# A change to a kernel

A Trainium2 kernel in raw Bass. Each change is traced through the code before it is run; then its result is given, and at the end why.

## The inputs

From the reference program:

~~~python
kernel_name = 'mk_recurrent_d2_jaxref_r8_e2d2df'
~~~

The reference program's inputs, by name, type and shape:

~~~text
L0_attn_x: float32 [2, 2048, 128]
L0_attn_Wq: float32 [128, 128]
L0_attn_bq: float32 [128]
L0_attn_Wk: float32 [128, 128]
L0_attn_bk: float32 [128]
L0_attn_Wv: float32 [128, 128]
L0_attn_bv: float32 [128]
L0_attn_Wo: float32 [128, 128]
L0_attn_bo: float32 [128]
L0_attn_rw: float32 [16, 8, 64]
L0_ffn_Wg: float32 [128, 8]
L0_ffn_W1: float32 [8, 128, 256]
L0_ffn_b1: float32 [8, 256]
L0_ffn_W2: float32 [8, 256, 128]
L0_ffn_b2: float32 [8, 128]
L1_attn_rope_cos: float32 [508, 4]
L1_attn_rope_sin: float32 [508, 4]
L1_attn_wq: float32 [128, 128]
L1_attn_wk: float32 [128, 128]
L1_attn_wv: float32 [128, 128]
L1_attn_wo: float32 [128, 128]
L1_attn_q_norm_w: float32 [8]
L1_attn_k_norm_w: float32 [8]
L1_ffn_Wg: float32 [128, 8]
L1_ffn_bg: float32 [8]
L1_ffn_W1: float32 [8, 128, 512]
L1_ffn_W2: float32 [8, 512, 128]
~~~

## The kernel

This version passes the check below. Parts that the changes do not touch are left out, as marked.

~~~python
from contextlib import ExitStack
import concourse.bass as bass
from concourse import mybir
F32 = mybir.dt.float32
BF16 = mybir.dt.bfloat16
ALU = mybir.AluOpType
ACT = mybir.ActivationFunctionType
X_AXIS = mybir.AxisListType.X
P = 128
BATCH, SEQ, D = 2, 2048, 128
TOK = BATCH * SEQ
TILES = TOK // P
CHUNK = 512
CHUNKS = TOK // CHUNK
TPC = CHUNK // P
HEADS = 16
DK = D // HEADS
PAIRS = HEADS // 2
FEAT = 64
EXPERTS = 8
LN_EPS = 1e-5
EPS = 1e-6
PARTS = 3
# ... lines 24 to 29 stand in the diff
    pass
class Step:
    def __init__(self, turn, per_turn, number):
        self.turn, self.per_turn, self.number = turn, per_turn, number
    def __add__(self, n):
        return Step(self.turn, self.per_turn, self.number + n)
    def at(self, each, more):
        constant = self.number * each + more
        return constant if self.turn is None else self.turn * (self.per_turn * each) + constant
def bc(ap, shape):
# ... lines 40 to 46 stand in the diff
                for semaphore in taken:
                    pool.sem_clear(semaphore)
# ... lines 49 to 55 stand in the diff
    with ExitStack() as ctx:
        cleared = stage_semaphores(k, ctx, "consts_")("cleared")
        block = ctx.enter_context(nc.Block())
        @block.gpsimd
        def _(pool):
            pool.memset(k.ident[:, :], 0.0).then_inc(cleared, 1)
# ... lines 62 to 74 stand in the diff
            n += 2
            for part in range(PARTS):
                pool.affine_select(out=k.expert_rows[:, :, :], in_=k.expert_rows[:, :, :],
                                   compare_op=ALU.not_equal, fill=1.0, base=-EXPERTS * part,
                                   pattern=[[-1, EXPERTS], [0, P]], channel_multiplier=1).then_inc(cleared, 1)
                n += 1
                pool.wait_ge(cleared, n)
            for group in range(4):
                head = group % 2
                cols = k.sum_parity[:, 9 * head:9 * head + 9]
                pool.affine_select(out=cols, in_=cols, compare_op=ALU.not_equal, fill=1.0, base=-32 * group,
                                   pattern=[[-1, 9]], channel_multiplier=1).then_inc(cleared, 1)
                n += 1
                pool.wait_ge(cleared, n)
            pool.memset(k.pair_mask[0:FEAT, 0:DK], 1.0).then_inc(cleared, 1)
            pool.wait_ge(cleared, n + 1)
            pool.memset(k.pair_mask[FEAT:P, DK:2 * DK], 1.0).then_inc(cleared, 1)
# ... lines 92 to 104 stand in the diff
        summed, centred, squared, varred, rooted, scaled, normed, turned, evacuated = (
            sem(n) for n in ("summed", "centred", "squared", "varred", "rooted", "scaled", "normed",
                             "turned", "evacuated"))
        block = ctx.enter_context(nc.Block())
        if x_dram is not None:
            x_tiles = x_dram.rearrange("b (t p) d -> p (b t) d", p=P)
            @block.sync
            def _(sp):
                for g in range(GROUPS):
                    sp.dma_start(x[:, g * GT:(g + 1) * GT, :], x_tiles[:, g * GT:(g + 1) * GT, :]).then_inc(x_in[g], 16)
                k.load_weights(sp)
        def tiles(g):
            return slice(g * GT, (g + 1) * GT)
        @block.vector
        def _(dve):
            def centre(g):
                if x_dram is not None:
                    dve.wait_ge(x_in[g], 16)
                nc.vector.tensor_reduce(total[:, tiles(g)], x[:, tiles(g), :], X_AXIS, ALU.add).then_inc(summed, 1)
                dve.wait_ge(summed, 2 * g + 1)
                nc.vector.tensor_scalar(mean[:, tiles(g)], total[:, tiles(g)], 1.0 / D, None, ALU.mult).then_inc(summed, 1)
                dve.wait_ge(summed, 2 * g + 2)
                nc.vector.tensor_tensor(xc[:, tiles(g), :], x[:, tiles(g), :],
                                        bc(mean[:, tiles(g)].unsqueeze(2), [P, GT, D]), ALU.subtract).then_inc(centred, 1)
            def variance(g):
                dve.wait_ge(squared, g + 1)
                nc.vector.tensor_reduce(total[:, tiles(g)], sq[:, tiles(g), :], X_AXIS, ALU.add).then_inc(varred, 1)
                dve.wait_ge(varred, 2 * g + 1)
                nc.vector.tensor_scalar(var[:, tiles(g)], total[:, tiles(g)], 1.0 / D, LN_EPS, ALU.mult, ALU.add).then_inc(varred, 1)
                dve.wait_ge(rooted, g + 1)
                nc.vector.reciprocal(rstd[:, tiles(g)], root[:, tiles(g)]).then_inc(scaled, 1)
# ... lines 136 to 141 left out
        def _(pool):
            for g in range(GROUPS):
                pool.wait_ge(scaled, g + 1)
                nc.gpsimd.tensor_tensor(sq[:, tiles(g), :], xc[:, tiles(g), :],
                                        bc(rstd[:, tiles(g)].unsqueeze(2), [P, GT, D]), ALU.mult).then_inc(normed, 1)
        @block.scalar
        def _(act):
            def square(g):
                act.wait_ge(centred, g + 1)
                nc.scalar.activation(sq[:, tiles(g), :], xc[:, tiles(g), :], ACT.Square).then_inc(squared, 1)
            square(0)
            for g in range(GROUPS):
                if g + 1 < GROUPS:
                    square(g + 1)
                act.wait_ge(varred, 2 * g + 2)
                nc.scalar.activation(root[:, tiles(g)], var[:, tiles(g)], ACT.Sqrt).then_inc(rooted, 1)
            for c in range(CHUNKS):
                act.wait_ge(turned, c + 1)
                nc.scalar.activation(xnT[:, c * CHUNK:(c + 1) * CHUNK], bank[:, c % 8, :], ACT.Copy).then_inc(evacuated, 1)
        @block.tensor
        def _(pe):
            for c in range(CHUNKS):
                pe.wait_ge(normed, c // 2 + 1)
                for t in range(TPC):
                    mm = nc.tensor.transpose(bank[:, c % 8, t * P:(t + 1) * P], sq[:, c * TPC + t, :], k.ident[:, :])
                mm.then_inc(turned, 1)
def linear_attention(k, w, sT):
    nc = k.nc
    xnT, bank = k.xnT, k.bank
    FR = 8
    with ExitStack() as ctx:
        sem = stage_semaphores(k, ctx, "la_")
        sb = lambda name, shape: ctx.enter_context(nc.sbuf_tensor(f"la_{name}", shape, F32))
# ... lines 175 to 185 left out
            sem(n) for n in ("cleared", "q_ready", "k_ready", "v_ready", "q_out", "k_out", "v_out", "feat_ready",
                             "feat_out", "feat_used", "kv_out", "kvT_ready", "weights_out",
                             "den_step", "out_ready", "s_ready", "s_out"))
        block = ctx.enter_context(nc.Block())
        CB = CHUNKS // BATCH
        NF = 2 * TPC * CB
        Q_BANK, K_BANK, V_BANK, F_BANK, KV_BANK, T_BANK = 0, 1, 2, 3, 5, 7
        NUM_BANK, DEN_BANK, S_BANK = (0, 2), (1, 7), 5
# ... lines 194 to 196 left out
        def _(pool):
            pool.memset(v[:, :, :, :], 0.0).then_inc(cleared, 1)
            pool.wait_ge(cleared, 1)
            pool.memset(v[:, :, :, 2 * DK:2 * DK + 1], 1.0).then_inc(cleared, 1)
            pool.memset(num_w[:, :, :], 0.0).then_inc(cleared, 1)
            pool.memset(den_w[:, :, :], 0.0).then_inc(cleared, 1)
# ... lines 203 to 285 left out
        def _(act):
            k.wait_weights(act)
            for b in range(BATCH):
                for c in range(CB):
                    n = CB * b + c
                    act.wait_ge(q_ready, n + 1)
                    nc.scalar.activation(qT[:, n * CHUNK:(n + 1) * CHUNK], bank[:, Q_BANK, :], ACT.Identity,
                                         bias=w.bq[:, :]).then_inc(q_out, 1)
                    act.wait_ge(k_ready, n + 1)
                    nc.scalar.activation(kT[:, n * CHUNK:(n + 1) * CHUNK], bank[:, K_BANK, :], ACT.Identity,
                                         bias=w.bk[:, :]).then_inc(k_out, 1)
                act.wait_ge(feat_used, 2 * NF * b + NF)
                nc.scalar.activation(kvT[:, :, :], bank[:, KV_BANK:KV_BANK + 2, 0:P], ACT.Copy).then_inc(kv_out, 1)
                for c in range(CB):
                    n = CB * b + c
                    act.wait_ge(s_ready, n + 1)
                    nc.scalar.activation(sT[:, n * CHUNK:(n + 1) * CHUNK], bank[:, S_BANK + n % 2, :], ACT.Identity,
                                         bias=w.bo[:, :]).then_inc(s_out, 1)
# ... lines 304 to 345 left out
def gates(k, tag, Wg, gT, gTf, bg=None, top=2):
    nc = k.nc
    bank, xnT = k.bank, k.xnT
    with ExitStack() as ctx:
        sem = stage_semaphores(k, ctx, f"{tag}_")
        sb = lambda name, shape, dt=F32: ctx.enter_context(nc.sbuf_tensor(f"{tag}_{name}", shape, dt))
        p = sb("probs", [P, TILES, EXPERTS])
        left = sb("left", [P, TILES, EXPERTS])
        hot = sb("hot", [P, TILES, EXPERTS])
        mask = sb("mask", [P, TILES, EXPERTS])
        one = sb("one", [P, TILES])
        col = sb("col", [P, EXPERTS])
        parts = sb("parts", [P, TILES, PARTS * EXPERTS], BF16)
        scored, stepped, exped, exp_ready, sum_ready, sum_done, gates_ready, turned, taken = (
            sem(n) for n in ("scored", "stepped", "exped", "exp_ready", "sum_ready", "sum_done", "gates_ready",
                             "turned", "taken"))
        block = ctx.enter_context(nc.Block())
        wide = [P, TILES, EXPERTS]
        LOGIT, SUM, TURN = 0, 1, 2
        per = 1024 // P
        @block.tensor
        def _(pe):
            k.wait_late(pe)
            for t in range(TILES):
                mm = nc.tensor.matmul(bank[:, LOGIT, t * EXPERTS:(t + 1) * EXPERTS], xnT[:, t * P:(t + 1) * P], Wg[:, :],
                                      start=True, stop=True)
            mm.then_inc(scored, 1)
            if top == 1:
                pe.wait_ge(sum_ready, 1)
                nc.tensor.matmul(bank[:, SUM, 0:EXPERTS], k.ones[:, :], col[:, :], start=True, stop=True).then_inc(sum_done, 1)
            pe.wait_ge(gates_ready, 1)
            for t in range(TILES):
                out = bank[:, TURN + t // per, :].bitcast(BF16)[0:PARTS * EXPERTS, (t % per) * P:(t % per + 1) * P]
                mm = nc.tensor.transpose(out, parts[:, t, :], k.identb[:, :])
                if t % per == per - 1:
                    mm.then_inc(turned, 1)
        @block.scalar
        def _(act):
            act.wait_ge(exp_ready, 1)
            nc.scalar.activation(p[:, :, :], left[:, :, :], ACT.Exp).then_inc(exped, 1)
            for n in range(TILES // per):
                act.wait_ge(turned, n + 1)
                src = bank[:, TURN + n, :].bitcast(BF16)[0:PARTS * EXPERTS, :]
                nc.scalar.activation(gT[:, n * per * P:(n + 1) * per * P], src, ACT.Copy).then_inc(taken, 1)
                if gTf is not None:
                    nc.scalar.activation(gTf[:, n * per * P:(n + 1) * per * P], src, ACT.Copy).then_inc(taken, 1)
        @block.vector
        def _(dve):
            n = 0
            def step(ins):
                nonlocal n
                ins.then_inc(stepped, 1)
                n += 1
                dve.wait_ge(stepped, n)
            tt, ts, red = nc.vector.tensor_tensor, nc.vector.tensor_scalar, nc.vector.tensor_reduce
            spread = lambda a: bc(a.unsqueeze(2), wide)
            k.wait_late(dve)
            dve.wait_ge(scored, 1)
# ... lines 404 to 408 left out
            tt(left[:, :, :], logits, spread(one[:, :]), ALU.subtract).then_inc(exp_ready, 1)
            dve.wait_ge(exped, 1)
# ... lines 411 to 427 left out
            if top == 1:
                red(col[:, :], p[:, :, :].rearrange("p t e -> p e t"), X_AXIS, ALU.add).then_inc(sum_ready, 1)
                dve.wait_ge(sum_done, 1)
                step(ts(col[:, :], bank[:, SUM, 0:EXPERTS], EPS, None, ALU.add))
                step(nc.vector.reciprocal(col[:, :], col[:, :]))
                step(tt(p[:, :, :], p[:, :, :], bc(col[:, :].unsqueeze(1), wide), ALU.mult))
                step(ts(p[:, :, :], p[:, :, :], float(TOK), None, ALU.mult))
            part = lambda i: parts[:, :, i * EXPERTS:(i + 1) * EXPERTS]
            step(nc.vector.tensor_copy(part(0), p[:, :, :]))
# ... lines 437 to 442 stand in the diff
    HB = hidden // P
    K = EXPERTS * HB
    R = 4
    with ExitStack() as ctx:
        sem = stage_semaphores(k, ctx, f"{tag}_")
        sb = lambda name, shape, dt=F32: ctx.enter_context(nc.sbuf_tensor(f"{tag}_{name}", shape, dt))
        gs = sb("gate", [P, 2, CHUNK])
        hs = sb("hidden", [P, R, CHUNK])
        hg = sb("gated", [P, R, CHUNK])
        g_ready, g_out, h_ready, h_out, hg_out, hg_used, y_out = (
            sem(n) for n in ("g_ready", "g_out", "h_ready", "h_out", "hg_out", "hg_used", "y_out"))
        block = ctx.enter_context(nc.Block())
        G_BANK, H_BANK, Y_BANK = (1, 2), (3, 4, 5, 7), 6
# ... lines 456 to 458 left out
        def _(pe):
            k.wait_late(pe)
            with pe.Fori(0, CHUNKS, 1) as i:
                x_in = xnT[:, bass.ds(i * CHUNK, CHUNK)]
                def second(n):
                    if n == 0:
                        pe.wait_ge(y_out, i + Y_FREE)
# ... lines 466 to 469 left out
                    mm = nc.tensor.matmul(bank[:, Y_BANK, :], W2[:, n, :], hg[:, n % R, :],
                                          start=(n == 0 and b2 is None), stop=(n == K - 1))
                    mm.then_inc(hg_used, 1)
                for n in range(K):
                    e, hb = n // HB, n % HB
                    if hb == 0:
                        pe.wait_ge(g_out, i * EXPERTS + (e - 1 + G_FREE))
                    pe.wait_ge(h_out, i * K + (n - R + 1 + H_FREE))
                    nc.tensor.matmul(bank[:, H_BANK[n % R], :], W1[:, n * P:(n + 1) * P], x_in,
                                     start=True, stop=True).then_inc(h_ready, 1)
# ... lines 480 to 487 left out
        def _(act):
            k.wait_late(act)
            act.sem_inc(g_out, G_FREE)
            act.sem_inc(h_out, H_FREE)
            act.sem_inc(y_out, Y_FREE)
            with act.Fori(0, CHUNKS, 1) as i:
                for n in range(K):
# ... lines 495 to 501 left out
                    if b1 is None:
                        ins = nc.scalar.activation(hs[:, n % R, :], bank[:, H_BANK[n % R], :], ACT.Relu)
                    else:
                        ins = nc.scalar.activation(hs[:, n % R, :], bank[:, H_BANK[n % R], :], ACT.Relu, bias=b1[:, n:n + 1])
# ... lines 506 to 509 left out
        def _(dve):
            dve.sem_inc(hg_out, HG_FREE)
            with dve.Fori(0, CHUNKS, 1) as i:
                for n in range(K):
                    e = n // HB
                    dve.wait_ge(g_out, i * EXPERTS + (e + 1 + G_FREE))
                    dve.wait_ge(h_out, i * K + (n + 1 + H_FREE))
                    dve.wait_ge(hg_used, i * K + (n - R + 1 + USED_FREE))
                    nc.vector.tensor_tensor(hg[:, n % R, :], hs[:, n % R, :], gs[:, e % 2, :], ALU.mult).then_inc(hg_out, 1)
        @block.gpsimd
        def _(pool):
            pool.sem_inc(hg_used, USED_FREE)
def add_gated(k, sT, gT):
    nc = k.nc
    bank = k.bank
    with ExitStack() as ctx:
        sem = stage_semaphores(k, ctx, "add_")
        product, turned, added = sem("product"), sem("turned"), sem("added")
        block = ctx.enter_context(nc.Block())
        @block.vector
        def _(dve):
            for c in range(CHUNKS + 1):
                if c < CHUNKS:
                    at = slice(c * CHUNK, (c + 1) * CHUNK)
                    nc.vector.tensor_tensor(sT[:, at], sT[:, at], gT[:, at], ALU.mult).then_inc(product, 1)
                if c:
                    dve.wait_ge(turned, c)
                    x = k.x[:, (c - 1) * TPC:c * TPC, :].rearrange("p t d -> p (t d)")
                    nc.vector.tensor_tensor(x, x, bank[:, (c - 1) % 8, :], ALU.add).then_inc(added, 1)
        @block.tensor
        def _(pe):
            for c in range(CHUNKS):
                pe.wait_ge(product, c + 1)
                for t in range(TPC):
                    at = (c * TPC + t) * P
                    mm = nc.tensor.transpose(bank[:, c % 8, t * P:(t + 1) * P], sT[:, at:at + P], k.ident[:, :])
                mm.then_inc(turned, 1)
# ... lines 547 to 551 left out
    bank, xnT = k.bank, k.xnT
    NG = SEQ // CHUNK
    with ExitStack() as ctx:
        sem = stage_semaphores(k, ctx, f"op{b}_")
        sb = lambda name, shape, dt=F32: ctx.enter_context(nc.sbuf_tensor(f"op{b}_{name}", shape, dt))
# ... lines 557 to 560 left out
        total, root, rstd = (st[:, i] for i in range(3))
# ... lines 562 to 564 left out
            sem(n) for n in ("cleared", "projected", "squared", "stat", "rooted", "scaled", "weighted", "roped",
                             "cast1", "left1", "cast2", "split_ready", "v_out", "turned", "taken_a", "taken_d"))
        block = ctx.enter_context(nc.Block())
        proj = bank[:, 0:TPC, :]
        qk_psum = [proj[:, :, i * D:(i + 1) * D].rearrange("p t (h e) -> p t h e", e=DK) for i in range(2)]
        flat = lambda t, i: t[:, i].rearrange("p t h e -> p (t h) e")
# ... lines 571 to 703 left out
def softmax_attention(k, b, QT, KT, V, attn):
    nc = k.nc
    bank = k.bank
# ... lines 707 to 710 left out
    R = 3
    PR = 8
    S_BANK, M_BANK, O_BANK, T_BANK = 0, 3, 6, 7
    AHEAD = 20
    SHIFTS_AFTER = 6
    with ExitStack() as ctx:
        sem = stage_semaphores(k, ctx, f"at{b}_")
        sb = lambda name, shape, dt=F32: ctx.enter_context(nc.sbuf_tensor(f"at{b}_{name}", shape, dt))
# ... lines 719 to 721 left out
        probs = sb("probs", [P, PR, CHUNK])
        tops = sb("tops", [P, 2, 2 * TPC, QC])
        neg = sb("neg", [P, 2 * TPC])
        left = sb("left", [P, 2, 2 * TPC])
# ... lines 726 to 730 left out
            sem(n) for n in ("cleared", "copy_allowed", "q_loaded", "k_loaded", "v_loaded", "m_ready", "m_out", "neg_ready",
                             "shift_step", "shift_ready", "shiftT_ready", "shift_in", "s_ready", "p_ready", "p_used",
                             "sums_out", "turned", "inv_ready", "attn_out", "pair_done"))
        block = ctx.enter_context(nc.Block())
# ... lines 735 to 737 left out
        ahead.turn = None
# ... lines 739 to 767 left out
            def load(pair, par):
                before_copy()
                chosen = lambda t, rows: t[rows, bass.ds(pair.at(1, 0), 1), :].rearrange("p a t -> p (a t)")
                nc.gpsimd.tensor_copy(queries[par][:, :], chosen(QT, slice(0, P))).then_inc(q_loaded, 1)
                pool.wait_ge(q_loaded, pair.at(1, 1))
                for h in range(2):
                    rows = slice(h * HEAD_ROWS, (h + 1) * HEAD_ROWS)
                    before_copy()
                    nc.gpsimd.tensor_copy(keys[par][h][rows, :], chosen(KT, rows)).then_inc(k_loaded, 1)
                    pool.wait_ge(k_loaded, pair.at(2, h + 1))
                before_copy()
                for h in range(2):
                    src = V[:, :, bass.ds(pair.at(2 * DK, h * DK), DK)]
                    nc.gpsimd.tensor_copy(values[par][:, :, h, 0:DK], src).then_inc(v_loaded, 1)
# ... lines 782 to 814 left out
        def _(pe):
# ... lines 816 to 858 left out
            def pair_steps(pair, chunk, par, final):
                for c in range(QC):
# ... lines 861 to 893 left out
                    for t in range(TPC):
                        mm = nc.tensor.matmul(bank[:, T_BANK, 256 + 18 * t:256 + 18 * (t + 1)], sumsT[:, t * P:(t + 1) * P],
# ... lines 896 to 903 left out
        def _(act):
            def take_shifts(m, par, c):
                act.wait_ge(shiftT_ready, m.at(1, 1))
                for h in range(2):
                    rows = slice(h * HEAD_ROWS + SHIFT, h * HEAD_ROWS + SHIFT + PARTS)
                    nc.scalar.activation(queries[par][rows, c * CHUNK:(c + 1) * CHUNK],
                                         bank[rows, T_BANK, 0:CHUNK // 2].bitcast(BF16), ACT.Copy).then_inc(shift_in, 1)
            def exponential(n, s):
# ... lines 912 to 914 left out
                nc.scalar.activation(probs[:, s % PR, :], bank[:, S_BANK + s % R, :], ACT.Exp).then_inc(p_ready, 1)
# ... lines 916 to 918 left out
            def pair_steps(pair, chunk, par, final):
                for c in range(QC):
# ... lines 921 to 929 left out
                    nc.scalar.activation(sumsT[:, :], bank[:, O_BANK, :], ACT.Copy).then_inc(sums_out, 1)
            turns(act, pair_steps)
        @block.vector
        def _(dve):
            TAKEN = AHEAD + G
            def maxima(m, of):
# ... lines 936 to 939 left out
                if of[-1] == S - 1:
# ... lines 941 to 943 left out
                    nc.vector.tensor_reduce(neg[:, :], tops[:, m.number % 2], X_AXIS, ALU.max, negate=True).then_inc(neg_ready, 1)
            maxima(Step(None, 0, 0), range(S))
            maxima(Step(None, 0, 1), range(TAKEN))
            def pair_steps(pair, chunk, par, final):
                for c in range(QC):
# ... lines 949 to 951 left out
                    if not (final and c >= QC - 2):
                        maxima(two_on(n), range(TAKEN))
                    dve.wait_ge(turned, n.at(1, 1))
                    sums = bank[:, T_BANK, 256:256 + 18 * TPC].rearrange("p (t h e) -> p t h e", h=2, e=DK + 1)
                    nc.vector.reciprocal(inv[:, :].rearrange("p (t h) -> p t h", h=2), sums[:, :, :, DK]).then_inc(inv_ready, 1)
                    dve.wait_ge(inv_ready, n.at(1, 1))
                    to = attn[:, c * TPC:(c + 1) * TPC, bass.ds(pair.at(2 * DK, 0), 2 * DK)]
                    nc.vector.tensor_tensor(to.rearrange("p t (h e) -> p t h e", h=2), sums[:, :, :, 0:DK],
# ... lines 960 to 966 stand in the diff
    with ExitStack() as ctx:
        sem = stage_semaphores(k, ctx, f"fin{b}_")
# ... lines 969 to 1012 stand in the diff
                sp.wait_ge(added, c + 1)
                t0 = (b * NG + c) * TPC
                sp.dma_start(out_tiles[:, t0:t0 + TPC, :], k.x[:, t0:t0 + TPC, :]).then_inc(stored, 16)
            sp.wait_ge(stored, 16 * NG)
def build(nc, a, out):
    with ExitStack() as whole:
        def sb(ctx, name, shape, dt=F32):
            return ctx.enter_context(nc.sbuf_tensor(name, shape, dt))
        k, w = Core(), Core()
        k.nc = nc
        k.whole = whole
        k.bank = whole.enter_context(nc.psum_tensor("bank", [P, 8, CHUNK], F32))
        k.x = sb(whole, "x", [P, TILES, D])
        k.xnT = sb(whole, "xnT", [P, TOK])
        k.ident = sb(whole, "ident", [P, P])
        k.identb = sb(whole, "identb", [P, P], BF16)
        k.ones = sb(whole, "ones", [P, P])
        k.expert_rows = sb(whole, "expert_rows", [PARTS * EXPERTS, EXPERTS, P], BF16)
        k.sum_parity = sb(whole, "sum_parity", [P, 18])
        k.pair_mask = sb(whole, "pair_mask", [P, 2 * DK])
        k.weight_rank = sb(whole, "weight_rank", [P, EXPERTS])
        w.wqkv = sb(whole, "wqkv", [P, 3 * D])
        w.woT = sb(whole, "woT", [P, D])
        w.norm_w = sb(whole, "norm_w", [P, 2, DK])
        w.cos = sb(whole, "cos", [P, TPC, DK // 2])
        w.sin = sb(whole, "sin", [P, TPC, DK // 2])
        w.Wg1 = sb(whole, "Wg1", [P, EXPERTS])
# ... lines 1040 to 1046 stand in the diff
        W11 = sb(second, "W11", [P, EXPERTS * hidden1])
        W21 = sb(second, "W21", [P, n1, D])
        first = ExitStack()
        w.Wq, w.Wk, w.Wv = (sb(first, n, [P, D]) for n in ("Wq", "Wk", "Wv"))
        w.Wo = sb(first, "Wo", [P, 2, D])
        w.rw = sb(first, "rw", [P, HEADS * FEAT])
        w.bq, w.bk, w.bo = (sb(first, n, [P, 1]) for n in ("bq", "bk", "bo"))
        w.bv = sb(first, "bv", [P, D])
        Wg0 = sb(first, "Wg0", [P, EXPERTS])
        W10 = sb(first, "W10", [P, EXPERTS * hidden0])
        W20 = sb(first, "W20", [P, n0, D])
        b10 = sb(first, "b10", [P, n0])
        b20 = sb(first, "b20", [PARTS * EXPERTS, D])
        sT = sb(first, "sT", [P, TOK])
        column = lambda v: v.rearrange("(p o) -> p o", o=1)
        spread = lambda v: v.rearrange("(o n) -> o n", o=1).partition_broadcast(P)
# ... lines 1063 to 1068 left out
        late_loads = [(Wg0[:, :], a["L0_ffn_Wg"]),
                      (W10[:, :].rearrange("p (e h) -> p e h", e=EXPERTS), a["L0_ffn_W1"].rearrange("e d h -> d e h")),
                      (W20[:, :, :], a["L0_ffn_W2"].rearrange("e (b p) d -> p (e b) d", p=P)),
                      (b10[:, :], a["L0_ffn_b1T"])]
        late_loads += [(b20[EXPERTS * i:EXPERTS * (i + 1), :], a["L0_ffn_b2"]) for i in range(PARTS)]
        late_loads += [(w.Wg1[:, :], a["L1_ffn_Wg"]), (w.bg1[:, :], spread(a["L1_ffn_bg"])),
                       (w.wqkv[:, 0:D], a["L1_attn_wqT"]), (w.wqkv[:, D:2 * D], a["L1_attn_wkT"]),
                       (w.wqkv[:, 2 * D:3 * D], a["L1_attn_wvT"]), (w.woT[:, :], a["L1_attn_woT"]),
                       (w.norm_w[:, 0, :], spread(a["L1_attn_q_norm_w"])), (w.norm_w[:, 1, :], spread(a["L1_attn_k_norm_w"])),
                       (W11[:, :].rearrange("p (e h) -> p e h", e=EXPERTS), a["L1_ffn_W1"].rearrange("e d h -> d e h")),
                       (W21[:, :, :], a["L1_ffn_W2"].rearrange("e (b p) d -> p (e b) d", p=P))]
        lead = TPC * P - ROPE
        for r, name in ((w.cos, "L1_attn_rope_cos"), (w.sin, "L1_attn_rope_sin")):
            late_loads += [(r[lead:P, 0, :], a[name][0:P - lead, :]),
                           (r[:, 1:TPC, :], a[name][P - lead:ROPE, :].rearrange("(t p) f -> p t f", p=P))]
# ... lines 1084 to 1089 stand in the diff
        k.wait_weights = lambda eng: eng.wait_ge(early, 16 * len(early_loads))
        k.wait_late = lambda eng: eng.wait_ge(late, 16 * len(late_loads))
        k.clear = [(w.rw[:, :], 0.0), (w.Wo[:, :, :], 0.0), (w.cos[:, :, :], 1.0), (w.sin[:, :, :], 0.0)]
        constants(k)
        normalise(k, "ln0", a["L0_attn_x"])
        linear_attention(k, w, sT)
        with ExitStack() as ctx:
# ... lines 1097 to 1110 stand in the diff
                QT = sb(ctx, f"QT{b}", [P, PAIRS, SEQ], BF16)
                KT = sb(ctx, f"KT{b}", [P, PAIRS, SEQ], BF16)
                V = sb(ctx, f"V{b}", [P, SEQ // P, D])
# ... lines 1114 to 1120 stand in the diff
    import concourse.bacc as _bacc
    from concourse import mybir as _mybir
    from concourse.bass_utils import run_bass_kernel_spmd as _run
    nc = _bacc.Bacc("TRN2", target_bir_lowering=False, num_devices=1)
    arrays, args = {}, {}
    for name, a in inputs.items():
        a = _np.asarray(a)
        if name in _TURNED:
# ... lines 1129 to 1134 left out
    out = nc.dram_tensor("out_dram", (BATCH, SEQ, D), F32, kind="ExternalOutput").ap()
# ... lines 1136 to 1138 left out
~~~

## The check

Each version is built for the chip and then run in the instruction-level simulator with its race detector on. The run must end, and the outputs must be finite and agree with the reference within bounds. A version can fail by a data race, a semaphore race, a deadlock, NaN or inf, wrong values, a read of memory that it has not written, or a refusal by the build. The simulator fills memory that was never written with NaN and refuses most reads of bytes that still belong to an earlier tile.

## Change 1, to the kernel above

~~~diff
--- before.py
+++ after.py
@@ -24,6 +24,8 @@
 GROUPS = 4
 GT = TILES // GROUPS
 ROPE = 508
+SLOT_TILES = TILES + EXPERTS - 1
+SLOTS = SLOT_TILES * P
 HEAD_ROWS = 64
 SHIFT = 32
 class Core:
@@ -40,7 +42,9 @@
     return ap.to_broadcast(shape)
 def stage_semaphores(k, ctx, stage):
     nc, taken = k.nc, []
-    def clear():
+    def clear(failed, *_):
+        if failed:
+            return
         with nc.Block() as block:
             @block.gpsimd
             def _(pool):
@@ -49,7 +53,7 @@
     def sem(name):
         taken.append(ctx.enter_context(nc.semaphore(stage + name)))
         return taken[-1]
-    ctx.callback(clear)
+    ctx.push(clear)
     return sem
 def constants(k):
     nc = k.nc
@@ -62,13 +66,19 @@
             pool.memset(k.identb[:, :], 0.0).then_inc(cleared, 1)
             pool.memset(k.expert_rows[:, :, :], 0.0).then_inc(cleared, 1)
             pool.memset(k.ones[:, :], 1.0)
+            pool.memset(k.before[:, :], 1.0).then_inc(cleared, 1)
+            pool.memset(k.zeros[:, :], 0.0).then_inc(k.zeros_ready, 1)
+            pool.iota(k.number[:, :], [[1, SLOT_TILES]], allow_small_or_imprecise_dtypes=True)
+            pool.iota(k.tile_start[:, :], [[P, TILES]], allow_small_or_imprecise_dtypes=True)
             for ap, value in k.clear:
                 pool.memset(ap, value)
             pool.memset(k.sum_parity[:, :], 0.0).then_inc(cleared, 1)
             pool.memset(k.pair_mask[:, :], 0.0).then_inc(cleared, 1)
             pool.memset(k.weight_rank[:, :], 0.0).then_inc(cleared, 1)
-            n = 6
+            n = 7
             pool.wait_ge(cleared, n)
+            pool.affine_select(out=k.before[:, :], in_=k.before[:, :], compare_op=ALU.is_ge, fill=0.0, base=-1,
+                               pattern=[[1, P]], channel_multiplier=-1)
             for m in (k.ident, k.identb):
                 pool.affine_select(out=m[:, :], in_=m[:, :], compare_op=ALU.not_equal, fill=1.0, base=0,
                                    pattern=[[-1, P]], channel_multiplier=1).then_inc(cleared, 1)
@@ -92,13 +102,13 @@
             pool.wait_ge(cleared, n + 2)
             for e in range(EXPERTS):
                 pool.memset(k.weight_rank[:, e:e + 1], float(EXPERTS - e))
-def normalise(k, tag, x_dram=None):
+def normalise(k, tag, x_dram=None, rows=None):
     nc = k.nc
     x, xnT, bank = k.x, k.xnT, k.bank
     with ExitStack() as ctx:
         sem = stage_semaphores(k, ctx, f"{tag}_")
         xc = ctx.enter_context(nc.sbuf_tensor(f"{tag}_centred", [P, TILES, D], F32))
-        sq = ctx.enter_context(nc.sbuf_tensor(f"{tag}_squares", [P, TILES, D], F32))
+        sq = rows if rows is not None else ctx.enter_context(nc.sbuf_tensor(f"{tag}_squares", [P, TILES, D], F32))
         st = ctx.enter_context(nc.sbuf_tensor(f"{tag}_stats", [P, 5, TILES], F32))
         total, mean, var, root, rstd = (st[:, i, :] for i in range(5))
         x_in = [sem(f"x_in{g}") for g in range(GROUPS)]
@@ -437,6 +447,226 @@
             step(tt(left[:, :, :], p[:, :, :], part(0), ALU.subtract))
             step(nc.vector.tensor_copy(part(1), left[:, :, :]))
             tt(part(2), left[:, :, :], part(1), ALU.subtract).then_inc(gates_ready, 1)
+def route(k, tag, Wg, bg, rows, r, sorted_dram):
+    nc = k.nc
+    bank, xnT = k.bank, k.xnT
+    with ExitStack() as ctx:
+        sem = stage_semaphores(k, ctx, f"{tag}_")
+        sb = lambda name, shape, dt=F32: ctx.enter_context(nc.sbuf_tensor(f"{tag}_{name}", shape, dt))
+        p = sb("probs", [P, TILES, EXPERTS])
+        left = sb("left", [P, TILES, EXPERTS])
+        hot = sb("hot", [P, TILES, EXPERTS])
+        counts = [sb(f"counts{i}", [P, TILES, EXPERTS]) for i in range(2)]
+        over = sb("over", [P, EXPERTS, TILES])
+        upto = sb("upto", [P, EXPERTS, EXPERTS])
+        tiles = sb("tiles", [P, 3, EXPERTS])
+        past = sb("past", [P, SLOT_TILES, EXPERTS])
+        at = sb("at", [P, SLOT_TILES])
+        one = sb("one", [P, TILES])
+        col = sb("col", [P, EXPERTS])
+        scored, stepped, exped, exp_ready, sum_ready, sum_done, hot_ready, counted, slot_ready, scattered = (
+            sem(n) for n in ("scored", "stepped", "exped", "exp_ready", "sum_ready", "sum_done", "hot_ready",
+                             "counted", "slot_ready", "scattered"))
+        block = ctx.enter_context(nc.Block())
+        wide = [P, TILES, EXPERTS]
+        LOGIT, SUM, WITHIN, TOTAL = 0, 1, 2, 3
+        NW = TILES * EXPERTS
+        @block.tensor
+        def _(pe):
+            for t in range(TILES):
+                mm = nc.tensor.matmul(bank[:, LOGIT, t * EXPERTS:(t + 1) * EXPERTS], xnT[:, t * P:(t + 1) * P], Wg[:, :],
+                                      start=True, stop=True)
+            mm.then_inc(scored, 1)
+            pe.wait_ge(hot_ready, 1)
+            flat = hot[:, :, :].rearrange("p t e -> p (t e)")
+            nc.tensor.matmul(bank[:, WITHIN, 0:NW], k.before[:, :], flat, start=True, stop=True)
+            nc.tensor.matmul(bank[:, TOTAL, 0:NW], k.ones[:, :], flat, start=True, stop=True).then_inc(counted, 1)
+            pe.wait_ge(sum_ready, 1)
+            nc.tensor.matmul(bank[:, SUM, 0:EXPERTS], k.ones[:, :], col[:, :], start=True, stop=True).then_inc(sum_done, 1)
+        @block.scalar
+        def _(act):
+            act.wait_ge(exp_ready, 1)
+            nc.scalar.activation(p[:, :, :], left[:, :, :], ACT.Exp).then_inc(exped, 1)
+        @block.gpsimd
+        def _(pool):
+            pool.wait_ge(k.zeros_stored, 16 * 8)
+            pool.wait_ge(slot_ready, 1)
+            for t in range(TILES):
+                pool.indirect_dma_start(sorted_dram, bass.IndirectOffsetOnAxis(ap=r.slot[:, t:t + 1], axis=0),
+                                        rows[:, t, :], None).then_inc(scattered, 16)
+            pool.wait_ge(scattered, 16 * TILES)
+        @block.vector
+        def _(dve):
+            n = 0
+            def step(ins):
+                nonlocal n
+                ins.then_inc(stepped, 1)
+                n += 1
+                dve.wait_ge(stepped, n)
+            tt, ts, red, cp = nc.vector.tensor_tensor, nc.vector.tensor_scalar, nc.vector.tensor_reduce, nc.vector.tensor_copy
+            spread = lambda a: bc(a.unsqueeze(2), wide)
+            in_bank = lambda i: bank[:, i, 0:NW].rearrange("p (t e) -> p t e", e=EXPERTS)
+            number = k.number[:, 0:EXPERTS]
+            tt(upto[:, :, :], bc(number.unsqueeze(2), [P, EXPERTS, EXPERTS]), bc(number.unsqueeze(1), [P, EXPERTS, EXPERTS]), ALU.is_ge)
+            dve.wait_ge(scored, 1)
+            step(tt(p[:, :, :], in_bank(LOGIT), bc(bg[:, :].unsqueeze(1), wide), ALU.add))
+            step(red(one[:, :], p[:, :, :], X_AXIS, ALU.max))
+            tt(left[:, :, :], p[:, :, :], spread(one[:, :]), ALU.subtract).then_inc(exp_ready, 1)
+            dve.wait_ge(exped, 1)
+            step(red(one[:, :], p[:, :, :], X_AXIS, ALU.add))
+            step(nc.vector.reciprocal(one[:, :], one[:, :]))
+            step(tt(p[:, :, :], p[:, :, :], spread(one[:, :]), ALU.mult))
+            step(red(one[:, :], p[:, :, :], X_AXIS, ALU.max))
+            step(tt(hot[:, :, :], p[:, :, :], spread(one[:, :]), ALU.is_equal))
+            step(tt(hot[:, :, :], hot[:, :, :], bc(k.weight_rank[:, :].unsqueeze(1), wide), ALU.mult))
+            step(red(one[:, :], hot[:, :, :], X_AXIS, ALU.max))
+            tt(hot[:, :, :], hot[:, :, :], spread(one[:, :]), ALU.is_equal).then_inc(hot_ready, 1)
+            dve.wait_ge(counted, 1)
+            step(cp(counts[0][:, :, :], in_bank(TOTAL)))
+            i, d = 0, 1
+            while d < TILES:
+                cp(counts[1 - i][:, 0:d, :], counts[i][:, 0:d, :])
+                step(tt(counts[1 - i][:, d:TILES, :], counts[i][:, d:TILES, :], counts[i][:, 0:TILES - d, :], ALU.add))
+                i, d = 1 - i, 2 * d
+            total = counts[i][:, TILES - 1, :]
+            mine, end, start = (tiles[:, j, :] for j in range(3))
+            step(tt(over[:, :, :], bc(total.unsqueeze(2), [P, EXPERTS, TILES]), bc(k.tile_start[:, :].unsqueeze(1), [P, EXPERTS, TILES]), ALU.is_gt))
+            step(red(mine, over[:, :, :], X_AXIS, ALU.add))
+            step(tt(upto[:, :, :], upto[:, :, :], bc(mine.unsqueeze(1), [P, EXPERTS, EXPERTS]), ALU.mult))
+            step(red(end, upto[:, :, :], X_AXIS, ALU.add))
+            step(tt(start, end, mine, ALU.subtract))
+            step(ts(start, start, float(P), None, ALU.mult))
+            step(tt(left[:, :, :], counts[i][:, :, :], bc(start.unsqueeze(1), wide), ALU.add))
+            step(tt(left[:, :, :], left[:, :, :], in_bank(TOTAL), ALU.subtract))
+            step(tt(left[:, :, :], left[:, :, :], in_bank(WITHIN), ALU.add))
+            step(tt(left[:, :, :], left[:, :, :], hot[:, :, :], ALU.mult))
+            step(red(one[:, :], left[:, :, :], X_AXIS, ALU.add))
+            cp(r.slot[:, :], one[:, :]).then_inc(slot_ready, 1)
+            step(tt(past[:, :, :], bc(k.number[:, :].unsqueeze(2), [P, SLOT_TILES, EXPERTS]), bc(end.unsqueeze(1), [P, SLOT_TILES, EXPERTS]), ALU.is_ge))
+            step(red(at[:, :], past[:, :, :], X_AXIS, ALU.add))
+            step(ts(at[:, :], at[:, :], float(EXPERTS - 1), float(r.hidden), ALU.min, ALU.mult))
+            cp(r.weight_at[:, :], at[:, :])
+            step(tt(p[:, :, :], p[:, :, :], hot[:, :, :], ALU.mult))
+            red(col[:, :], p[:, :, :].rearrange("p t e -> p e t"), X_AXIS, ALU.add).then_inc(sum_ready, 1)
+            dve.wait_ge(sum_done, 1)
+            step(ts(col[:, :], bank[:, SUM, 0:EXPERTS], EPS, None, ALU.add))
+            step(nc.vector.reciprocal(col[:, :], col[:, :]))
+            step(tt(p[:, :, :], p[:, :, :], bc(col[:, :].unsqueeze(1), wide), ALU.mult))
+            step(ts(p[:, :, :], p[:, :, :], float(TOK), None, ALU.mult))
+            red(r.gate[:, :], p[:, :, :], X_AXIS, ALU.add)
+def sorted_experts(k, tag, W1, W2, r, rows, sorted_dram, made_dram):
+    nc = k.nc
+    bank = k.bank
+    HB = r.hidden // P
+    GROUP_OF = 13
+    NG = SLOT_TILES // GROUP_OF
+    assert NG * GROUP_OF == SLOT_TILES
+    with ExitStack() as ctx:
+        sem = stage_semaphores(k, ctx, f"{tag}_")
+        sb = lambda name, shape, dt=F32: ctx.enter_context(nc.sbuf_tensor(f"{tag}_{name}", shape, dt))
+        slots = sb("slots", [P, SLOT_TILES, D])
+        slotsT = sb("slotsT", [P, SLOTS])
+        xT = sb("xT", [P, P])
+        h = sb("h", [P, r.hidden])
+        hT = sb("hT", [P, r.hidden])
+        x_in = [sem(f"x_in{g}") for g in range(NG)]
+        (x_turned, xT_out, x_ready, h_ready, h_out, h_turned, hT_out, y_ready, y_out, y_stored, gathered,
+         scaled) = (sem(n) for n in ("x_turned", "xT_out", "x_ready", "h_ready", "h_out", "h_turned", "hT_out", "y_ready",
+                                     "y_out", "y_stored", "gathered", "scaled"))
+        x_allowed = sem("x_allowed")
+        block = ctx.enter_context(nc.Block())
+        H_BANK, HT_BANK, Y_BANK = 0, 1, 2
+        NT = -(-SLOT_TILES // TPC)
+        T_BANKS = 4
+        dram_tiles = lambda d, g: d[g * GROUP_OF * P:(g + 1) * GROUP_OF * P, :].rearrange("(j p) d -> p j d", p=P)
+        group = lambda g: slots[:, g * GROUP_OF:(g + 1) * GROUP_OF, :]
+        in_bank = lambda n: min(TPC, SLOT_TILES - n * TPC)
+        @block.sync
+        def _(sp):
+            for g in range(NG):
+                sp.dma_start(group(g), dram_tiles(sorted_dram, g)).then_inc(x_in[g], 16)
+            for g in range(NG):
+                sp.wait_ge(y_out, (g + 1) * GROUP_OF)
+                sp.dma_start(dram_tiles(made_dram, g), group(g)).then_inc(y_stored, 16)
+        @block.tensor
+        def _(pe):
+            for n in range(NT):
+                if n >= T_BANKS:
+                    pe.wait_ge(xT_out, n - T_BANKS + 1)
+                pe.wait_ge(x_in[min(n * TPC + in_bank(n) - 1, SLOT_TILES - 1) // GROUP_OF], 16)
+                for i in range(in_bank(n)):
+                    mm = nc.tensor.transpose(bank[:, 3 + n % T_BANKS, i * P:(i + 1) * P], slots[:, n * TPC + i, :], k.ident[:, :])
+                mm.then_inc(x_turned, 1)
+            def hidden(j, at):
+                pe.wait_ge(x_ready, j + 1)
+                nc.tensor.matmul(bank[:, H_BANK, 0:r.hidden], xT[:, :], W1[:, bass.ds(at, r.hidden)], start=True, stop=True).then_inc(h_ready, 1)
+            def turn(j):
+                pe.wait_ge(h_out, j + 1)
+                for i in range(HB):
+                    mm = nc.tensor.transpose(bank[:, HT_BANK, i * P:(i + 1) * P], h[:, i * P:(i + 1) * P], k.ident[:, :])
+                mm.then_inc(h_turned, 1)
+            def made(j, at):
+                pe.wait_ge(hT_out, j + 1)
+                for i in range(HB):
+                    mm = nc.tensor.matmul(bank[:, Y_BANK, 0:D], hT[:, i * P:(i + 1) * P], W2[:, bass.ds(at + i * P, D)],
+                                          start=(i == 0), stop=(i == HB - 1))
+                mm.then_inc(y_ready, 1)
+            load = lambda j: pe.value_load(r.weight_at[0:1, j], min_val=0, max_val=(EXPERTS - 1) * r.hidden)
+            hidden(0, load(slice(0, 1)))
+            turn(0)
+            with pe.Fori(0, SLOT_TILES - 1, 1) as i:
+                now, before = load(bass.ds(i + 1, 1)), load(bass.ds(i, 1))
+                hidden(i + 1, now)
+                pe.wait_ge(y_out, i)
+                made(i, before)
+                turn(i + 1)
+            pe.wait_ge(y_out, SLOT_TILES - 1)
+            made(SLOT_TILES - 1, load(slice(SLOT_TILES - 1, SLOT_TILES)))
+        @block.gpsimd
+        def _(pool):
+            pool.wait_ge(xT_out, NT)
+            nc.gpsimd.tensor_copy(xT[:, :], slotsT[:, 0:P]).then_inc(x_ready, 1)
+            with pool.Fori(0, SLOT_TILES - 1, 1) as i:
+                pool.wait_ge(h_ready, i + 1)
+                pool.sem_inc(x_allowed, 1)
+                nc.gpsimd.tensor_copy(xT[:, :], slotsT[:, bass.ds(i * P + P, P)]).then_inc(x_ready, 1)
+            pool.wait_ge(y_stored, 16 * NG)
+            for t in range(TILES):
+                pool.indirect_dma_start(rows[:, t, :], None, made_dram,
+                                        bass.IndirectOffsetOnAxis(ap=r.slot[:, t:t + 1], axis=0)).then_inc(gathered, 16)
+        @block.scalar
+        def _(act):
+            for n in range(0, NT, 2):
+                act.wait_ge(x_turned, n + 1)
+                nc.scalar.activation(slotsT[:, n * CHUNK:n * CHUNK + in_bank(n) * P], bank[:, 3 + n % T_BANKS, 0:in_bank(n) * P],
+                                     ACT.Copy).then_inc(xT_out, 1)
+                if n + 1 < NT:
+                    act.wait_ge(x_turned, n + 2)
+                    nc.scalar.activation(slotsT[:, (n + 1) * CHUNK:(n + 1) * CHUNK + in_bank(n + 1) * P],
+                                         bank[:, 3 + (n + 1) % T_BANKS, 0:in_bank(n + 1) * P], ACT.Copy).then_inc(xT_out, 1)
+            def relu(j):
+                act.wait_ge(h_ready, j + 1)
+                nc.scalar.activation(h[:, :], bank[:, H_BANK, 0:r.hidden], ACT.Relu).then_inc(h_out, 1)
+            def keep(j, to):
+                act.wait_ge(y_ready, j + 1)
+                nc.scalar.activation(to.rearrange("p a d -> p (a d)"), bank[:, Y_BANK, 0:D], ACT.Copy).then_inc(y_out, 1)
+            relu(0)
+            with act.Fori(0, SLOT_TILES - 1, 1) as i:
+                relu(i + 1)
+                keep(i, slots[:, bass.ds(i, 1), :])
+            keep(SLOT_TILES - 1, slots[:, SLOT_TILES - 1:SLOT_TILES, :])
+            for g in range(GROUPS):
+                act.wait_ge(scaled, g + 1)
+                nc.scalar.activation(rows[:, g * GT:(g + 1) * GT, :], rows[:, g * GT:(g + 1) * GT, :], ACT.Silu)
+        @block.vector
+        def _(dve):
+            with dve.Fori(0, SLOT_TILES, 1) as i:
+                dve.wait_ge(h_turned, i + 1)
+                nc.vector.tensor_copy(hT[:, :], bank[:, HT_BANK, 0:r.hidden]).then_inc(hT_out, 1)
+            for g in range(GROUPS):
+                dve.wait_ge(gathered, 16 * GT * (g + 1))
+                part = rows[:, g * GT:(g + 1) * GT, :]
+                nc.vector.tensor_tensor(part, part, bc(r.gate[:, g * GT:(g + 1) * GT].unsqueeze(2), [P, GT, D]), ALU.mult).then_inc(scaled, 1)
 def experts(k, tag, W1, W2, gT, hidden, out, b1=None, b2=None, gTf=None):
     nc = k.nc
     bank, xnT = k.bank, k.xnT
@@ -960,7 +1190,7 @@
                                             bc(inv[:, :].rearrange("p (t h) -> p t h", h=2).unsqueeze(3), [P, TPC, 2, DK]),
                                             ALU.mult).then_inc(attn_out, 1)
             turns(dve, pair_steps)
-def finish(k, b, w, attn, gT, out_dram):
+def finish(k, b, w, attn, g_rows, out_dram):
     nc = k.nc
     bank = k.bank
     NG = SEQ // CHUNK
@@ -969,44 +1199,38 @@
         sb = lambda name, shape: ctx.enter_context(nc.sbuf_tensor(f"fin{b}_{name}", shape, F32))
         attnT = sb("attnT", [P, NG, CHUNK])
         product = sb("product", [P, NG, CHUNK])
-        turned, taken, projected, gated, back, added, stored = (
-            sem(n) for n in ("turned", "taken", "projected", "gated", "back", "added", "stored"))
+        turned, taken, projected, gated, added, stored = (
+            sem(n) for n in ("turned", "taken", "projected", "gated", "added", "stored"))
         block = ctx.enter_context(nc.Block())
         out_tiles = out_dram.rearrange("b (t p) d -> p (b t) d", p=P)
         @block.tensor
         def _(pe):
-            for c in range(NG + 2):
+            for c in range(NG + 1):
                 if c < NG:
                     for t in range(TPC):
-                        mm = nc.tensor.transpose(bank[:, c % 2, t * P:(t + 1) * P], attn[:, c * TPC + t, :], k.ident[:, :])
-                        if c >= 2 and t == 0:
-                            pass
+                        mm = nc.tensor.transpose(bank[:, c, t * P:(t + 1) * P], attn[:, c * TPC + t, :], k.ident[:, :])
                     mm.then_inc(turned, 1)
-                if 0 <= c - 1 < NG:
+                if c:
                     pe.wait_ge(taken, c)
-                    nc.tensor.matmul(bank[:, 2 + (c - 1) % 2, :], w.woT[:, :], attnT[:, c - 1, :], start=True, stop=True).then_inc(projected, 1)
-                if c >= 2:
-                    pe.wait_ge(gated, c - 1)
                     for t in range(TPC):
-                        mm = nc.tensor.transpose(bank[:, 4 + (c - 2), t * P:(t + 1) * P], product[:, c - 2, t * P:(t + 1) * P], k.ident[:, :])
-                    mm.then_inc(back, 1)
+                        mm = nc.tensor.matmul(bank[:, NG + c - 1, t * P:(t + 1) * P], attnT[:, c - 1, t * P:(t + 1) * P], w.woT[:, :],
+                                              start=True, stop=True)
+                    mm.then_inc(projected, 1)
         @block.scalar
         def _(act):
             for c in range(NG):
                 act.wait_ge(turned, c + 1)
-                nc.scalar.activation(attnT[:, c, :], bank[:, c % 2, :], ACT.Copy).then_inc(taken, 1)
+                nc.scalar.activation(attnT[:, c, :], bank[:, c, :], ACT.Copy).then_inc(taken, 1)
         @block.vector
         def _(dve):
-            for c in range(NG + 1):
-                if c < NG:
-                    dve.wait_ge(projected, c + 1)
-                    at = SEQ * b + c * CHUNK
-                    nc.vector.tensor_tensor(product[:, c, :], bank[:, 2 + c % 2, :], gT[:, at:at + CHUNK], ALU.mult).then_inc(gated, 1)
-                if c:
-                    dve.wait_ge(back, c)
-                    t0 = (b * NG + c - 1) * TPC
-                    x = k.x[:, t0:t0 + TPC, :].rearrange("p t d -> p (t d)")
-                    nc.vector.tensor_tensor(x, x, bank[:, 4 + (c - 1), :], ALU.add).then_inc(added, 1)
+            def flat(a, c):
+                t0 = (b * NG + c) * TPC
+                return a[:, t0:t0 + TPC, :].rearrange("p t d -> p (t d)")
+            for c in range(NG):
+                dve.wait_ge(projected, c + 1)
+                nc.vector.tensor_tensor(product[:, c, :], bank[:, NG + c, :], flat(g_rows, c), ALU.mult).then_inc(gated, 1)
+                dve.wait_ge(gated, c + 1)
+                nc.vector.tensor_tensor(flat(k.x, c), flat(k.x, c), product[:, c, :], ALU.add).then_inc(added, 1)
         @block.sync
         def _(sp):
             for c in range(NG):
@@ -1040,7 +1264,21 @@
         w.bg1 = sb(whole, "bg1", [P, EXPERTS])
         early = whole.enter_context(nc.semaphore("early_weights_in"))
         late = whole.enter_context(nc.semaphore("late_weights_in"))
-        g1T = sb(whole, "g1T", [P, TOK])
+        g_rows = sb(whole, "g_rows", [P, TILES, D])
+        g0T = g_rows[:, :, :].rearrange("p t d -> p (t d)")
+        k.before = sb(whole, "before", [P, P])
+        k.zeros = sb(whole, "zeros", [P, SLOTS * D // P // 8])
+        k.number = sb(whole, "number", [P, SLOT_TILES])
+        k.tile_start = sb(whole, "tile_start", [P, TILES])
+        k.zeros_ready = whole.enter_context(nc.semaphore("zeros_ready"))
+        k.zeros_stored = whole.enter_context(nc.semaphore("zeros_stored"))
+        sorted_dram = nc.dram_tensor("sorted_tokens", (SLOTS, D), F32).ap()
+        made_dram = nc.dram_tensor("made_of_sorted", (SLOTS, D), F32).ap()
+        r = Core()
+        r.hidden = a["L1_ffn_W1"].shape[2]
+        r.gate = sb(whole, "gate1", [P, TILES])
+        r.slot = sb(whole, "slot", [P, TILES], mybir.dt.uint32)
+        r.weight_at = sb(whole, "weight_at", [P, SLOT_TILES], mybir.dt.int32)
         hidden0, hidden1 = a["L0_ffn_W1"].shape[2], a["L1_ffn_W1"].shape[2]
         n0, n1 = EXPERTS * hidden0 // P, EXPERTS * hidden1 // P
         second = ExitStack()
@@ -1084,6 +1322,10 @@
         def load_weights(sp):
             for to, of in early_loads:
                 sp.dma_start(to, of).then_inc(early, 16)
+            sp.wait_ge(k.zeros_ready, 1)
+            zero_rows = sorted_dram.rearrange("a d -> (a d)").rearrange("(i p f) -> i p f", i=8, p=P)
+            for i in range(8):
+                sp.dma_start(zero_rows[i], k.zeros[:, :]).then_inc(k.zeros_stored, 16)
             for to, of in late_loads:
                 sp.dma_start(to, of).then_inc(late, 16)
         k.load_weights = load_weights
@@ -1097,14 +1339,12 @@
             gT = sb(ctx, "g0_parts", [PARTS * EXPERTS, TOK], BF16)
             gTf = sb(ctx, "g0_parts32", [PARTS * EXPERTS, TOK])
             gates(k, "gate0", Wg0, gT, gTf, top=2)
-            experts(k, "ffn0", W10, W20, gT, hidden0, g1T, b10, b20, gTf)
-        add_gated(k, sT, g1T)
+            experts(k, "ffn0", W10, W20, gT, hidden0, g0T, b10, b20, gTf)
+        add_gated(k, sT, g0T)
         first.close()
-        normalise(k, "ln1")
-        with ExitStack() as ctx:
-            gT = sb(ctx, "g1_parts", [PARTS * EXPERTS, TOK], BF16)
-            gates(k, "gate1", w.Wg1, gT, None, w.bg1, top=1)
-            experts(k, "ffn1", W11, W21, gT, hidden1, g1T)
+        normalise(k, "ln1", rows=g_rows)
+        route(k, "route", w.Wg1, w.bg1, g_rows, r, sorted_dram)
+        sorted_experts(k, "ffn1", W11, W21[:, :, :].rearrange("p n d -> p (n d)"), r, g_rows, sorted_dram, made_dram)
         second.close()
         for b in range(BATCH):
             with ExitStack() as ctx:
@@ -1114,7 +1354,7 @@
                 attn = sb(ctx, f"attn{b}", [P, SEQ // P, D])
                 attention_operands(k, b, w, QT, KT, V)
                 softmax_attention(k, b, QT, KT, V, attn)
-                finish(k, b, w, attn, g1T, out)
+                finish(k, b, w, attn, g_rows, out)
 _TURNED = {"L1_attn_wq": "L1_attn_wqT", "L1_attn_wk": "L1_attn_wkT", "L1_attn_wv": "L1_attn_wvT", "L1_attn_wo": "L1_attn_woT"}
 def kernel(**inputs):
     import numpy as _np
~~~

### Trace

1. Hunks in order.
- Constants: adds `SLOT_TILES` = 32 + 8 - 1 = 39 and `SLOTS` = 4992.
- `stage_semaphores`: `ctx.push(clear)`, with a skip on failure.
- `constants`: memsets of `k.before` and `k.zeros`, two iotas, `n = 7`, one more `affine_select`.
- `normalise`: `sq` may be the `rows` tensor.
- New `route`: banks 0-3, indirect scatters to `sorted_dram`.
- New `sorted_experts`: banks 0-6, loops of 38 or 39 trips, DRAM round trip, gathers into `rows`.
- `finish`: banks 0-3 for transposes, 4-7 for projections, no turn back.
- `build`: `g_rows` replaces `g1T`; new constants, two DRAM tensors, `r`, zero stores on SP, new calls.

2. Constants. The counted memsets are ident, identb, expert_rows, before, sum_parity, pair_mask and weight_rank, seven in all, and `n = 7` matches. `k.zeros` increments `k.zeros_ready` instead. The select on `k.before` comes after `pool.wait_ge(cleared, n)`, so its memset is complete. It keeps 1 where m - p - 1 >= 0, so `before` as stationary operand counts earlier partitions. `number` and `tile_start` are read only in `route`, several blocks later.

3. Semaphore clearing. `push` registers before the semaphores are entered, as `callback` did, so the exit order is unchanged. `clear` returns None, so nothing is swallowed.

4. Zero stores. 4992 * 128 / 8 / 128 = 624 floats per partition, which is the width of `k.zeros`. SP waits `zeros_ready` at 1, raised in an earlier block. Eight DMAs give 128, and the scatter's Pool waits `16 * 8`, the full total. No partial wait exists on `zeros_stored`.

5. `normalise(rows=g_rows)`. Do old bytes of `g0T` collide? `add_gated` reads them on DVE in an earlier block. In ln1 ACT writes the squares, DVE reduces them, and Pool overwrites them after `scaled`. After ln1 `rows` holds the normalised tokens. This closes.

6. Dropped `wait_late` in `route`. Who guarantees `Wg1` and `bg1`? In gate0, PE and DVE each executed `k.wait_late`, whose threshold is all late loads. Both sit later on the same engines, so the data is present.

7. `route` arithmetic. Five scan passes with d = 1, 2, 4, 8, 16 leave `i` = 1. Each pass copies the head without an increment, then `step`s the tail add; the Trainium skill's PSUM page gives the Vector engine's queue as strict FIFO, and the wait on the later add sits between head and next reader. `over` gives ceil(total/128), `upto` the inclusive sum, and `start` the exclusive sum times 128. Slot = start + inclusive - own tile + within, masked by `hot`. Ties are broken by `weight_rank`, so slots are unique. At most 39 tiles are needed: sum of ceilings <= 32 + 7. `weight_at` is min(past, 7) * hidden. Values close.

8. `route` waits. PE: `scored`, then `hot_ready`, `counted`, `sum_ready`, `sum_done`. DVE raises `hot_ready` before waiting `counted`, and `sum_ready` before `sum_done`. No cycle. Scatters wait `slot_ready`, and the only wait on `scattered` is 512 = 16 * 32, the total. That one is safe.

9. `sorted_experts` front. NT = 10, and the last bank has 3 tiles. n = 3 covers tiles 12-15 and waits group 1; group 0 was waited at n = 0. n = 9 covers 36-38 and waits group 2. Bank reuse: n = 4 waits `xT_out` at 1, n = 9 waits 6. Each load group has its own `x_in[g]`.

10. Main loop. `hidden(0)` needs `x_ready` 1, after `xT_out` 10. `turn(0)` needs `h_out` 1. Trip i = 0: `hidden(1)` needs `x_ready` 2, which Pool gives after `h_ready` 1; `made(0)` needs `hT_out` 1; `turn(1)` needs `h_out` 2 from `relu(1)`, ahead of `keep(0)` on ACT. Trip 20: `y_out` 20 means `keep(19)` is done, so Y_BANK is free. Trip 37: `hidden(38)`, `y_out` 37, `made(37)`, `turn(38)`. The tail waits `y_out` 38 and does `made(38)`. DVE runs 39 trips, matching 39 `h_turned`. No cycle.

11. Overwrites in that loop. Can `relu(i+1)` overwrite `h` while `turn(i)` reads? It waits the increment of `hidden(i+1)`, which follows `turn(i)` on PE, and the Trainium skill states that matmuls complete in program order. The same closes `hT` and `xT`. H_BANK is rewritten only after `turn(i)` waited `h_out` i+1; HT_BANK only after `made(i)` waited `hT_out` i+1. `x_allowed` has no waiter and does no harm. `W2` offset at + i*128 equals (e*HB + i)*128. Good.

12. DRAM return. SP waits `y_out` at 13, 26, 39. Pool waits `y_stored` at 48, the total, before gathering.

13. Gathers. Pool issues 32 DMAs without a wait between them, all `.then_inc(gathered, 16)`. DVE runs `dve.wait_ge(gathered, 16 * GT * (g + 1))`, with GT = 8: thresholds 128, 256, 384, 512. Do the first eight gathers alone make 128? The Trainium skill's DMA page says that SWDGE has each of 16 engines post +1 on its own, and that nothing orders DMAs across engines; two DMAs in flight on one semaphore can let a wait pass early. Example: fifteen engines finish t = 0..7, giving 120, and eight of them finish t = 8, giving 128, while engine 15 has not landed t = 0.

14. Does anything order them? Pool has no wait in the loop, and DVE has only this semaphore. DVE then reads and writes `rows[:, 0:8, :]`, with a gather possibly still writing there. Only the fourth threshold, 512, is exact. The wait at 128 can be met by increments of later gathers, a semaphore race; the unordered bytes behind it are its consequence.

15. `finish`. Banks c and NG + c are disjoint. The matmul of attnT block by `woT` gives token-major rows, matching `g_rows` and `k.x`. DVE waits its own `gated` before the add. The old `back` semaphore went with both its wait and its increment. Closes.

16. Weighing. Everything else in the printed lines closes; the space total cannot be formed from them. The remaining fault is `gathered`: three partial thresholds over 32 DMAs in flight. Other stages wait only totals or give one semaphore per group. The detector should report that the wait is met by differing increments. The doubt is whether it treats gathers on one Pool queue as ordered, in which case the version passes. The forecast is a semaphore race.

Verdict before the run: it fails with a semaphore race (chance of passing: 42 in 100).

### Result

The version was refused by the build.

~~~text
AssertionError: iota needs a channel_multiplier
  line 1376, in kernel: build(nc, args, out)
  line 1335, in build: constants(k)
  line 63, in constants: @block.gpsimd
  line 71, in _: pool.iota(k.number[:, :], [[1, SLOT_TILES]], allow_small_or_imprecise_dtypes=True)
~~~

## Trying a fix

The build stops in `constants`, in the block that starts at line 63: line 71, the iota on `k.number`, lacks a `channel_multiplier`; lines 1376 and 1335 are only calls. The iota on `k.tile_start` below it has the same omission. `route` compares both rows with values alike on all partitions, so each must read 0 to 38, or 0, 128 up to 3968, everywhere: the multiplier is 0. A second build fault lies behind it. Change 1 binds `r = Core()` in `build`, but the later `for r, name in ((w.cos, ...), (w.sin, ...))` binds the same name, so `route` receives the tensor `w.sin`, which has no `slot`. `r` has to stay the record up to `route` and `sorted_experts`. Renaming the loop variable, used in three lines, keeps every new use of `r` as written.

~~~diff
--- before.py
+++ after.py
@@ -69,6 +69,6 @@
             pool.memset(k.before[:, :], 1.0).then_inc(cleared, 1)
             pool.memset(k.zeros[:, :], 0.0).then_inc(k.zeros_ready, 1)
-            pool.iota(k.number[:, :], [[1, SLOT_TILES]], allow_small_or_imprecise_dtypes=True)
-            pool.iota(k.tile_start[:, :], [[P, TILES]], allow_small_or_imprecise_dtypes=True)
+            pool.iota(k.number[:, :], [[1, SLOT_TILES]], channel_multiplier=0, allow_small_or_imprecise_dtypes=True)
+            pool.iota(k.tile_start[:, :], [[P, TILES]], channel_multiplier=0, allow_small_or_imprecise_dtypes=True)
             for ap, value in k.clear:
                 pool.memset(ap, value)
@@ -1317,7 +1317,7 @@
                        (W21[:, :, :], a["L1_ffn_W2"].rearrange("e (b p) d -> p (e b) d", p=P))]
         lead = TPC * P - ROPE
-        for r, name in ((w.cos, "L1_attn_rope_cos"), (w.sin, "L1_attn_rope_sin")):
-            late_loads += [(r[lead:P, 0, :], a[name][0:P - lead, :]),
-                           (r[:, 1:TPC, :], a[name][P - lead:ROPE, :].rearrange("(t p) f -> p t f", p=P))]
+        for table, name in ((w.cos, "L1_attn_rope_cos"), (w.sin, "L1_attn_rope_sin")):
+            late_loads += [(table[lead:P, 0, :], a[name][0:P - lead, :]),
+                           (table[:, 1:TPC, :], a[name][P - lead:ROPE, :].rearrange("(t p) f -> p t f", p=P))]
         def load_weights(sp):
             for to, of in early_loads:
~~~

The iotas name their partition step, and `r` still denotes the record with `slot`, `gate`, `weight_at` and `hidden` when `route` is called. The rope loads keep their operands, and no wait or allocation changes. Both faults stopped the build, so nothing after them has been tested: the partial thresholds on `gathered` from steps 13 and 14 are the chief risk, followed by the space total and the indirect DMA calls. A failure is somewhat likelier than a pass. Chance of passing: 35 in 100.

The patched version failed with a semaphore race.

~~~text
SemaphoreRace: DVE (I-3546) waits for semaphore $190 ffn1_gathered >= 128, which can be met by Pool (I-3383) (incremented it to 16), Pool (I-3386) (incremented it to 32), Pool (I-3389) (incremented it to 48), Pool (I-3392) (incremented it to 64), Pool (I-3395) (incremented it to 80), Pool (I-3398) (incremented it to 96), Pool (I-3401) (incremented it to 112), Pool (I-3404) (incremented it to 128) and also by Pool (I-3425) (incremented it to 240), Pool (I-3428) (incremented it to 256), Pool (I-3431) (incremented it to 272), Pool (I-3434) (incremented it to 288), Pool (I-3437) (incremented it to 304), Pool (I-3440) (incremented it to 320), Pool (I-3443) (incremented it to 336), Pool (I-3446) (incremented it to 352): on hardware the wait may pass after either.
~~~

### A second try, on top of the first

The run shows that the first cause was right: the build refusals are gone and a fault they hid shows, the one of steps 13 and 14. DVE waits for `gathered` >= 128 = 16 * 8, the first of four thresholds. The message counts Pool's first eight gathers, 16 to 128, and names as alternatives increments to 240 through 352, those of t = 14 to 21. Pool issues all 32 without a wait, so these are ordered neither after DVE's wait nor after the counted increments. The repair must keep other groups' increments out of each wait. One semaphore per group, as `x_in` has, does it: each gets 8 * 16 = 128 and its wait asks for that total. Waiting for 512 once would also do, but would drop the overlap by group.

~~~diff
--- before.py
+++ after.py
@@ -571,7 +571,8 @@
         hT = sb("hT", [P, r.hidden])
         x_in = [sem(f"x_in{g}") for g in range(NG)]
-        (x_turned, xT_out, x_ready, h_ready, h_out, h_turned, hT_out, y_ready, y_out, y_stored, gathered,
+        gathered = [sem(f"gathered{g}") for g in range(GROUPS)]
+        (x_turned, xT_out, x_ready, h_ready, h_out, h_turned, hT_out, y_ready, y_out, y_stored,
          scaled) = (sem(n) for n in ("x_turned", "xT_out", "x_ready", "h_ready", "h_out", "h_turned", "hT_out", "y_ready",
-                                     "y_out", "y_stored", "gathered", "scaled"))
+                                     "y_out", "y_stored", "scaled"))
         x_allowed = sem("x_allowed")
         block = ctx.enter_context(nc.Block())
@@ -634,5 +635,5 @@
             for t in range(TILES):
                 pool.indirect_dma_start(rows[:, t, :], None, made_dram,
-                                        bass.IndirectOffsetOnAxis(ap=r.slot[:, t:t + 1], axis=0)).then_inc(gathered, 16)
+                                        bass.IndirectOffsetOnAxis(ap=r.slot[:, t:t + 1], axis=0)).then_inc(gathered[t // GT], 16)
         @block.scalar
         def _(act):
@@ -665,5 +666,5 @@
                 nc.vector.tensor_copy(hT[:, :], bank[:, HT_BANK, 0:r.hidden]).then_inc(hT_out, 1)
             for g in range(GROUPS):
-                dve.wait_ge(gathered, 16 * GT * (g + 1))
+                dve.wait_ge(gathered[g], 16 * GT)
                 part = rows[:, g * GT:(g + 1) * GT, :]
                 nc.vector.tensor_tensor(part, part, bc(r.gate[:, g * GT:(g + 1) * GT].unsqueeze(2), [P, GT, D]), ALU.mult).then_inc(scaled, 1)
~~~

Each of the four semaphores receives exactly eight increments of 16, and DVE waits for all 128 before it touches that group's rows, so no other gather can meet the wait. The stage takes three more semaphores; they are cleared and released with the rest. `y_stored` and `scattered` are already waited at their totals. What remains is a data race or wrong values not yet reported. A pass is likely. Chance of passing: 84 in 100.

The patched version passed the check.

The run confirms that the build accepts both iotas and the record `r`, and that the race on `gathered` is gone; the patched version was not run on a chip. Of the two build faults, only the missing `channel_multiplier` was reported; "Both faults stopped the build" and "the build refusals are gone" say more than the runs show. That the name `r` would have stopped the build next is read from the code, since no run reached it with the iotas mended. The patch cures all three faults. It costs three semaphores and keeps the overlap by group. "The repair must keep other groups' increments out of each wait" is too strong: a Pool wait for each group's total before the next group's gathers would also order them.

## Why change 1 failed

The iota builder takes no default for the step per partition; that rule comes from its message. A Python name holds what was bound to it last; before the change, `build` kept nothing in `r` across the rope loop. For a wait for at least a count, an uncounted increment is safe when ordered after the wait or after the counted increments. The printed lines of the old kernel have no gathers; change 1 adds them all on one semaphore.

On a chip. The build refuses this version, so no program exists and nothing reaches a chip.

The trace in hindsight. Step 2 missed the fault. It said of the iotas only that "`number` and `tile_start` are read only in `route`", and did not test the calls' arguments. The printed contrast was at hand: the `affine_select` calls shown in `constants` pass both `base` and `channel_multiplier`, and the two new iotas pass neither. That is a reason to check the call, not a proof: the iotas that passed still give no `base`. Step 16 carried this on with "Everything else in the printed lines closes", which is false for the two iotas and for the name `r`, so the forecast missed the refusal by the build.

A second place went unvisited: the rope loop in `build`, which stands after `r = Core()` and before the call of `route`. No step compared the two uses of the name.

Steps 13 and 14 hold. The semaphore race they forecast was real, but the build faults hid it until the first try had removed them. The doubt in step 16, whether gathers on one Pool queue count as ordered, was settled by that run for this wait on their shared semaphore: there they do not.

To carry over. When a change adds an instruction the kernel has not used before, check its argument list against its neighbours of the same kind before tracing its data. When it adds a short name such as `r` to a long function, look for later lines that rebind it before its use.
